# A change to a kernel

A Trainium2 kernel in Tile. Each change is traced through the code before it is run; then its result is given, and at the end why.

## The inputs

From the reference program:

~~~python
kernel_name = 'mk_flamingo_gated_d2_seqx_r4_b9f3e1'
~~~

The reference program's inputs, by name, type and shape:

~~~text
x: float32 [32, 112, 256]
ctx_512: float32 [32, 375, 128]
g_xattn: float32 [2]
g_ffn: float32 [2]
L0_xattn_Wq: float32 [256, 256]
L0_xattn_bq: float32 [256]
L0_xattn_Wk: float32 [128, 256]
L0_xattn_bk: float32 [256]
L0_xattn_Wv: float32 [128, 256]
L0_xattn_bv: float32 [256]
L0_xattn_Wo: float32 [256, 256]
L0_xattn_bo: float32 [256]
L0_ffn_wf: float32 [256, 256]
L0_ffn_uf: float32 [256, 256]
L0_ffn_bf: float32 [256]
L0_ffn_wi: float32 [256, 256]
L0_ffn_ui: float32 [256, 256]
L0_ffn_bi: float32 [256]
L0_ffn_wc: float32 [256, 256]
L0_ffn_uc: float32 [256, 256]
L0_ffn_bc: float32 [256]
L0_ffn_wo: float32 [256, 256]
L0_ffn_uo: float32 [256, 256]
L0_ffn_bo: float32 [256]
L0_ffn_in_c: float32 [256]
L1_xattn_Wq: float32 [256, 1024]
L1_xattn_Wk: float32 [128, 1024]
L1_xattn_Wv: float32 [128, 1024]
L1_xattn_Wo: float32 [1024, 256]
L1_xattn_bo: float32 [256]
L1_ffn_centroids: float32 [64, 256]
L1_ffn_expert_biases: float32 [64]
L1_ffn_Ws_up: float32 [256, 128]
L1_ffn_Ws_down: float32 [128, 256]
L1_ffn_W_up: float32 [64, 256, 128]
L1_ffn_W_down: float32 [64, 128, 256]
~~~

## The kernel

This version passes the check below. Parts that the changes do not touch are left out, as marked.

~~~python
from contextlib import ExitStack
import concourse.bass as bass
import concourse.tile as tile
from concourse import mybir
from concourse._compat import with_exitstack
from concourse.masks import make_identity
F32 = mybir.dt.float32
BF16 = mybir.dt.bfloat16
I32 = mybir.dt.int32
AF = mybir.ActivationFunctionType
ALU = mybir.AluOpType
AX = mybir.AxisListType
PSUM = bass.MemoryType.PSUM
DRAM = bass.MemoryType.DRAM
B, S, D = 32, 112, 256
LKV, DC = 375, 128
NH = 16
KC, NKC = 125, 3
G = 4
NG = B // G
GT = G * S
# ... lines 22 to 29 stand in the diff
EPS = 1e-5
REPLACED = -3.0e38
C_BQ, C_BK, C_BV, C_INC, C_BG = 0, 2, 4, 6, 8
R_BO0, R_BOF, R_BO1, R_EB, R_G = 0, 256, 512, 768, 832
NROW = 836
@with_exitstack
def flamingo_kernel(ctx: ExitStack, tc: tile.TileContext, a: dict, out: bass.AP):
    nc = tc.nc
    const = ctx.enter_context(tc.tile_pool(name="const", bufs=1))
    ident = const.tile([128, 128], F32, tag="ident", name="ident")
    make_identity(nc, ident)
    eps = const.tile([S, 1], F32, tag="eps", name="eps")
    nc.gpsimd.memset(eps, EPS)
    cols = const.tile([128, 14], F32, tag="cols", name="cols")
    nc.sync.dma_start(cols, a["cols"])
    rows = const.tile([S, NROW], F32, tag="rows", name="rows")
    nc.sync.dma_start(rows, a["rows"].partition_broadcast(S))
    tg = const.tile([S, 4], F32, tag="tg", name="tg")
    nc.scalar.activation(tg, rows[:, R_G : R_G + 4], AF.Tanh)
# ... lines 49 to 55 stand in the diff
        earlier, ones[:S, :S], [[1, S]], ALU.is_gt, 0.0, base=0, channel_multiplier=-1
# ... lines 57 to 66 stand in the diff
    nc.vector.tensor_copy(e_col, e_col32)
    place32 = const.tile([S, G, TOPK], I32, tag="place32", name="place32")
    nc.gpsimd.iota(place32, [[S * TOPK, G], [1, TOPK]], base=0, channel_multiplier=TOPK)
# ... lines 70 to 76 stand in the diff
    nc.sync.dma_start(cent, a["centT"].rearrange("(c p) e -> p c e", p=128))
    dram = ctx.enter_context(tc.tile_pool(name="dram", bufs=1, space=DRAM))
    xrows = dram.tile([E * NT, PW], F32, tag="xrows", name="xrows")
    yrows = dram.tile([NT * TOPK, D], F32, tag="yrows", name="yrows")
    def disjoint(group, ins):
        tc.declare_no_dep(ins.ins, group=group, reason="other rows")
# ... lines 83 to 88 stand in the diff
        st = small.tile([S, 6], F32, tag="bn", name=f"bn_{b}")
        nc.vector.bn_stats(st, xs[b // G][:, b % G, :])
        nc.vector.bn_aggr(stats[:, b, :], st)
    def inverse_std(tag):
        sd = small.tile([S, B], F32, tag="sd", name=f"sd_{tag}", bufs=1)
        nc.scalar.activation(sd, stats[:, :, 1], AF.Sqrt, bias=eps)
        rstd = small.tile([S, B], F32, tag="rstd", name=f"rstd_{tag}", bufs=2)
        nc.vector.reciprocal(rstd, sd)
        return rstd
    def normed_T(g, rstd, dst, psum, tag, pool=None, ptag="mm"):
        xn = (pool or work).tile([S, G, D], F32, tag="xn", name=f"xn_{tag}_{g}")
        for j in range(G):
            b = g * G + j
            nc.vector.tensor_scalar(
                xn[:, j, :], xs[g][:, j, :], stats[:, b, 0:1], rstd[:, b : b + 1],
                ALU.subtract, ALU.mult,
            )
        for c in range(2):
            pt = psum.tile([128, GT], F32, tag=ptag, name=f"ptx_{tag}_{g}_{c}")
            for j in range(G):
                nc.tensor.transpose(
                    pt[:, j * S : (j + 1) * S], xn[:, j, c * 128 : (c + 1) * 128], ident[:S, :S]
                )
            nc.vector.tensor_copy(dst[:, c, :], pt)
    def add_gated(b, branch, gate):
        xb = xs[b // G][:, b % G, :]
        nc.vector.scalar_tensor_tensor(xb, branch, tg[:, gate : gate + 1], xb, ALU.mult, ALU.add)
        row_stats(b)
    def output_rows(pools, tag, b, oT, w, nchunk, bias, gate):
        po = pools["ps_m"].tile([S, D], F32, tag="mm", name=f"po_{tag}_{b}")
        for c in range(nchunk):
            nc.tensor.matmul(
                po, oT[:, c, :], w[:, c, :], start=(c == 0), stop=(c == nchunk - 1)
            )
# ... lines 123 to 202 stand in the diff
            )
            nc.vector.tensor_tensor(
                pick, pick, w[:, j, :].unsqueeze(1).to_broadcast([S, TOPK, E]), ALU.mult
            )
            nc.vector.tensor_reduce(row[:, j, P_W : P_W + 8], pick, AX.X, ALU.add)
            nc.vector.tensor_scalar(
                row[:, j, P_SLOT : P_SLOT + 8], slots[:, j, :], -1.0, None, ALU.add
            )
            nc.vector.tensor_scalar(at[:, j, :], slots[:, j, :], -1.0, None, ALU.add)
            for k in range(TOPK):
                disjoint("xrows", nc.gpsimd.indirect_dma_start(
                    out=xrows[:, :],
                    out_offset=bass.IndirectOffsetOnAxis(ap=at[:, j, k : k + 1], axis=0),
                    in_=row[:, j, :], in_offset=None,
                    bounds_check=E * NT - 1, oob_is_err=False,
                ))
            yield
    with ExitStack() as att:
        cpool = att.enter_context(tc.tile_pool(name="ctxT", bufs=1))
        cts = [cpool.tile([DC, G, LKV], F32, tag=f"c{g}", name=f"c{g}") for g in range(NG)]
        with ExitStack() as ph:
            wp = ph.enter_context(tc.tile_pool(name="w0", bufs=1))
            wq = wp.tile([128, 2, NH, 32], F32, tag="wq", name="wq0")
            wk = wp.tile([DC, NH, 32], F32, tag="wk", name="wk0")
            wv = wp.tile([DC, 2 * D], F32, tag="wv", name="wv0")
            wo = wp.tile([128, 2, D], F32, tag="wo", name="wo0")
            with tc.tile_pool(name="w0in", bufs=1) as wi:
                wq_in = wi.tile([128, 2, D], F32, tag="wq", name="wq0_in")
                wk_in = wi.tile([DC, D], F32, tag="wk", name="wk0_in")
                nc.sync.dma_start(
                    xs[0], a["x"][0:G].rearrange("b s d -> s b d")
# ... lines 234 to 237 left out
                bq = wp.tile([128, 2, 2], F32, tag="bq", name="bq0")
                bk = wp.tile([128, 2, 2], F32, tag="bk", name="bk0")
                nc.vector.memset(bq, 0.0)
                nc.vector.memset(bk, 0.0)
                for dst, col in ((bk, C_BK), (bq, C_BQ)):
                    for i in range(4):
                        for r in range(2):
                            lo = 64 * r + 16 * i
                            nc.scalar.dma_start(
                                dst[32 * i : 32 * i + 16, :, r],
# ... lines 248 to 259 left out
            for g in range(1, NG):
                nc.sync.dma_start(
                    xs[g], a["x"][g * G : (g + 1) * G].rearrange("b s d -> s b d")
                )
                nc.sync.dma_start(cts[g], a["ctxT"][:, g * G : (g + 1) * G, :])
            one = wp.tile([128, 1], F32, tag="one", name="one0")
            nc.vector.tensor_reduce(
                one, ident.rearrange("p (a j) -> p j a", j=32)[:, 16, :], AX.X, ALU.add
# ... lines 268 to 270 left out
            nc.vector.tensor_tensor(bk4, bk4, one.to_broadcast([128, 4]), ALU.add)
            vs = []
            for i in range(2):
                v = wp.tile([KC, NKC, NH, 32], F32, tag=f"v{i}", name=f"v0_{i}")
# ... lines 275 to 283 left out
            kvp = ph.enter_context(tc.tile_pool(name="kv0", bufs=2))
            ps_s = ph.enter_context(tc.tile_pool(name="ps_s0", bufs=5, space=PSUM))
            ps_m = ph.enter_context(tc.tile_pool(name="ps_m0", bufs=3, space=PSUM))
            xTs, qps, kTs, qas, pTs, outs = {}, {}, {}, {}, {}, {}
            def rstd0(g):
                t0 = g * G
                for b in range(t0, t0 + G):
                    row_stats(b)
                rs = small.tile([S, G], F32, tag="rs", name=f"rs0_{g}")
# ... lines 293 to 295 left out
            def turned0(g, rs):
                xT = xTs[g] = kvp.tile([128, 2, GT], F32, tag="xT", name=f"xTa_{g}", bufs=1)
# ... lines 298 to 303 left out
                for c in range(2):
                    pt = ps_m.tile([128, GT], F32, tag="mm", name=f"ptx_a0_{g}_{c}")
# ... lines 306 to 314 left out
                pq = ps_m.tile([128, GT], F32, tag="mm", name=f"pq0_{g}_{i}")
# ... lines 316 to 326 left out
                pk = ps_m.tile([128, LKV], F32, tag="mm", name=f"pk0_{n}")
# ... lines 328 to 334 left out
                pv = ps_m.tile([KC, 2, NH // 2, 16], F32, tag="mm", name=f"pv0_{b}_{kc}")
# ... lines 336 to 343 left out
            def quad(n, js, m, ks):
                if 0 <= n < 4 * B:
                    b, g, j0 = n // 4, n % 4, n // 4 % G * S
# ... lines 347 to 370 left out
            def with_max(n):
                b, g, j0 = n // 4, n % 4, n // 4 % G * S
                pm = ps_m.tile([128, S], F32, tag="mm", name=f"pm0_{n}")
# ... lines 374 to 380 left out
            def values_of(n):
# ... lines 382 to 386 left out
                po = ps_m.tile([128, S], F32, tag="mm", name=f"pav0_{n}")
# ... lines 388 to 394 left out
            def divided(b):
                oU = outs[b]
                pn = ps_m.tile([S, NH, 32], F32, tag="mm", name=f"pn_{b}")
# ... lines 398 to 401 left out
                on = outs[b] = kvp.tile([S, NH, 16], F32, tag="on", name=f"on_{b}")
# ... lines 403 to 405 left out
            def turned_back(b):
                on = outs[b].rearrange("p h j -> p (h j)")
                pb = ps_m.tile([128, 2, S], F32, tag="mm", name=f"pb0_{b}")
# ... lines 409 to 423 left out
            rs = None
            for n in range(4 * B + 6):
# ... lines 426 to 436 left out
                if b // G + 1 < NG and b % G == 1 and g == 3:
                    rs = rstd0(b // G + 1)
# ... lines 439 to 448 left out
        with ExitStack() as ph:
            wp = ph.enter_context(tc.tile_pool(name="wr", bufs=1))
# ... lines 451 to 463 left out
            ps_g = ph.enter_context(tc.tile_pool(name="ps_g", bufs=2, space=PSUM))
            ps_m = ph.enter_context(tc.tile_pool(name="ps_mr", bufs=2, space=PSUM))
            rstd = inverse_std("r")
            xTs = []
            def norm_r(g):
                xT = wp.tile([128, 2, GT], F32, tag=f"xT{g}", name=f"xTr_{g}")
                normed_T(g, rstd, xT, ps_m, "r")
                xTs.append(xT)
            def from_x(t):
                ps = []
                for q in range(3):
                    pg = ps_g.tile([128, 2, S], F32, tag=f"g{q}", name=f"pg{q}_{t}")
                    for m in range(2):
                        for k in range(2):
                            nc.tensor.matmul(
                                pg[:, m, :], wg[:, k, q * D + m * 128 : q * D + m * 128 + 128],
# ... lines 480 to 482 left out
                    ps.append(pg)
                return ps
            cT = rp.tile([128, 2, S], F32, tag="c", name="c_init")
            nc.vector.tensor_copy(
                cT, cols[:, C_INC : C_INC + 2].unsqueeze(2).to_broadcast([128, 2, S])
# ... lines 488 to 490 left out
            for t in range(B):
                if t % G == 0 and t // G + 1 < NG:
                    norm_r(t // G + 1)
                gates = []
                for q in range(3):
                    for m in range(2):
                        for k in range(2):
                            nc.tensor.matmul(
                                ps[q][:, m, :],
                                ug[:, k, q * D + m * 128 : q * D + m * 128 + 128], cT[:, k, :],
                                start=False, stop=(m == 1 and k == 1), skip_group_check=True,
                            )
                    gt = rp.tile([128, 2, S], F32, tag=f"gate{q}", name=f"gate{q}_{t}")
                    for m in range(2):
                        nc.scalar.activation(
                            gt[:, m, :], ps[q][:, m, :], AF.Tanh if q == 0 else AF.Sigmoid,
                            bias=cols[:, C_BG + 2 * q + m : C_BG + 2 * q + m + 1],
                        )
                    gates.append(gt)
                if t + 1 < B:
                    ps = from_x(t + 1)
                tanh_g, sig_i, sig_f = gates
                nc.vector.tensor_tensor(tanh_g, tanh_g, sig_i, ALU.mult)
                nc.vector.tensor_tensor(sig_f, sig_f, cT, ALU.mult)
                cT = rp.tile([128, 2, S], F32, tag="c", name=f"c_{t}")
                nc.vector.tensor_tensor(cT, tanh_g, sig_f, ALU.add)
            pc = ps_m.tile([S, D], F32, tag="mm", name="pc")
            for k in range(2):
                nc.tensor.matmul(pc, cT[:, k, :], uot[:, k, :], start=(k == 0), stop=(k == 1))
            cterm = rp.tile([S, D], F32, tag="cterm", name="cterm", bufs=1)
            nc.vector.tensor_tensor(cterm, pc, rows[:, R_BOF : R_BOF + D], ALU.add)
            for t in range(B):
                po = ps_m.tile([S, D], F32, tag="mm", name=f"ph_{t}")
                for k in range(2):
                    nc.tensor.matmul(
                        po, xTs[t // G][:, k, (t % G) * S : (t % G + 1) * S], wot[:, k, :],
                        start=(k == 0), stop=(k == 1),
                    )
                h = work.tile([S, D], F32, tag="t", name=f"h_{t}")
                nc.vector.tensor_tensor(h, po, cterm, ALU.add)
                nc.scalar.activation(h, h, AF.Tanh)
                add_gated(t, h, 2)
        with ExitStack() as ph:
            wp = ph.enter_context(tc.tile_pool(name="w1", bufs=1))
            wq = wp.tile([128, 2, INNER], F32, tag="wq", name="wq1")
            wk = wp.tile([DC, INNER], F32, tag="wk", name="wk1")
            wv = wp.tile([DC, INNER], F32, tag="wv", name="wv1")
            wo = wp.tile([128, 8, D], F32, tag="wo", name="wo1")
            nc.sync.dma_start(wq, a["wq1"].rearrange("(c p) m -> p c m", p=128))
            nc.sync.dma_start(wk, a["wk1"])
            nc.sync.dma_start(wv, a["wv1"])
            nc.sync.dma_start(wo, a["wo1"].rearrange("(c p) m -> p c m", p=128))
            pp = ph.enter_context(tc.tile_pool(name="p1", bufs=2))
            kvp = ph.enter_context(tc.tile_pool(name="kv1", bufs=2))
# ... lines 545 to 554 stand in the diff
                normed_T(g, rstd, xTs[g], ps_m, "a1")
            def queries1(h, c):
                if c == 0:
                    qTs[h] = kvp.tile([128, 8, 2 * S], F32, tag="qT", name=f"qT1_{h}")
                xT, t0 = xTs[h // 2], h % 2 * 2 * S
                pq = ps_m.tile([128, 2 * S], F32, tag="mm", name=f"pq1_{h}_{c}")
                for k in range(2):
                    nc.tensor.matmul(
                        pq, wq[:, k, c * 128 : (c + 1) * 128], xT[:, k, t0 : t0 + 2 * S],
                        start=(k == 0), stop=(k == 1),
                    )
                nc.vector.tensor_scalar(qTs[h][:, c, :], pq, 0.125, None, ALU.mult)
            def keys1(n, i):
                if n >= N:
                    return
# ... lines 570 to 572 left out
                pk = ps_m.tile([128, LKV], F32, tag="mm", name=f"pk1_{n}_{i}")
# ... lines 574 to 577 left out
                nc.scalar.copy(kTs[n][:, i, :], pk)
            def values1(n, lo, m):
                if n >= N:
# ... lines 581 to 585 left out
                pv = ps_m.tile([KC, m, 256], F32, tag="mm", name=f"pv1_{n}_{lo}")
# ... lines 587 to 593 left out
                else:
                    nc.scalar.copy(vs[n][:, lo : lo + m, :], pv)
            def scores1(n):
                if n >= N:
                    return
                b, g = n // 4, n % 4
                kT, qT, j0 = kTs[n], qTs[b // 2], b % 2 * S
                p = pp.tile([S, G, LKV], F32, tag="p", name=f"p_a1_{n}")
                nmax = small.tile([S, 4], F32, tag="nmax", name=f"nmax_a1_{n}")
                tot = small.tile([S, 4], F32, tag="tot", name=f"tot_a1_{n}")
                ps[n] = p, tot
                for j in range(4):
                    i, r0 = j // 2, 64 * (j % 2)
                    sc = ps_s.tile([S, LKV], F32, tag="s", name=f"ps_a1_{n}_{j}")
                    nc.tensor.matmul(
                        sc, qT[r0 : r0 + 64, 2 * g + i, j0 : j0 + S], kT[r0 : r0 + 64, i, :],
                        start=True, stop=True,
                    )
                    nc.vector.tensor_reduce(nmax[:, j : j + 1], sc, AX.X, ALU.max, negate=True)
                    nc.scalar.activation(
                        p[:, j, :], sc, AF.Exp,
                        bias=nmax[:, j : j + 1], accum_out=tot[:, j : j + 1],
                    )
            def normal1(n):
                if n >= N:
                    return
                p, tot = ps[n]
                inv = small.tile([S, 4], F32, tag="inv", name=f"inv_a1_{n}")
                nc.vector.reciprocal(inv, tot)
                for j in range(4):
                    nc.vector.tensor_scalar(
                        p[:, j, :], p[:, j, :], inv[:, j : j + 1], None, ALU.mult
                    )
            def turn1(n, kc):
                if not 0 <= n < N:
# ... lines 629 to 632 left out
                pt = ps_m.tile([KC, 4 * S], F32, tag="mm", name=f"pt_a1_{n}_{kc}")
                for j in range(4):
                    nc.tensor.transpose(
                        pt[:, j * S : (j + 1) * S], p[:, j, kc * KC : (kc + 1) * KC],
                        ident[:S, :S],
                    )
                if kc:
                    nc.scalar.copy(pTs[n][:, kc, :], pt)
                else:
                    nc.vector.tensor_copy(pTs[n][:, kc, :], pt)
            def values_of(n):
                if not 0 <= n < N:
                    return
                b, g = n // 4, n % 4
                pT, v = pTs.pop(n), vs.pop(n)
                if g == 0:
                    outs[b] = kvp.tile([128, 8, S], F32, tag="oT", name=f"oT1_{b}")
                po = ps_m.tile([128, 2, S], F32, tag="mm", name=f"pav1_{n}")
                for i in range(2):
                    for kc in range(NKC):
                        for r in range(2):
                            j = 2 * i + r
                            nc.tensor.matmul(
                                po[64 * r : 64 * r + 64, i, :], v[:, kc, 64 * j : 64 * j + 64],
                                pT[:, kc, j * S : (j + 1) * S],
                                start=(kc == 0), stop=(kc == NKC - 1),
                            )
                nc.vector.tensor_copy(outs[b][:, 2 * g : 2 * g + 2, :], po)
            def output1(n):
                if not 0 <= n < N:
                    return
                b, g = n // 4, n % 4
                if g == 0:
                    pos[b] = ps_o.tile([S, D], F32, tag="o", name=f"po_a1_{b}")
                for c in (2 * g, 2 * g + 1):
                    nc.tensor.matmul(
                        pos[b], outs[b][:, c, :], wo[:, c, :], start=(c == 0), stop=(c == 7)
                    )
                if g == 3:
                    t = work.tile([S, D], F32, tag="t", name=f"to_a1_{b}")
# ... lines 673 to 680 stand in the diff
            turned1(0)
            for c in range(8):
                queries1(0, c)
            for i in range(2):
                keys1(0, i)
            values1(0, 0, 2)
            values1(0, 2, 1)
            for n in range(N + 3):
                scores1(n)
                values_of(n - 2)
                output1(n - 3)
                keys1(n + 1, 0)
                turn1(n - 1, 0)
                values1(n + 1, 0, 2)
                turn1(n - 1, 1)
                normal1(n)
                keys1(n + 1, 1)
                turn1(n - 1, 2)
                values1(n + 1, 2, 1)
                h, c = n // 8 + 1, n % 8
                if h < B // 2:
                    if c == 0 and h % 2 == 0:
                        turned1(h // 2)
# ... lines 704 to 722 stand in the diff
    ps_x = moe.enter_context(tc.tile_pool(name="ps_x", bufs=2, space=PSUM))
# ... lines 724 to 820 stand in the diff
            first[:, 2 * n : 2 * n + 2].unsqueeze(2).to_broadcast([128, 2, 8]), ALU.is_equal,
        )
        both = small.tile([128, 2, 2, 8], F32, tag="both", name=f"both_{n}")
        nc.vector.tensor_tensor(
# ... lines 825 to 837 stand in the diff
        for i in range(2):
            for k in range(2):
# ... lines 840 to 897 stand in the diff
        if n == 0:
            rows_in(0)
            rows_in(1)
        if n + 2 < N:
            rows_in(n + 2)
        if n < N:
            turned(n)
        if 0 <= n - 1 < N:
            up(n - 1)
        if 0 <= n - 2 < N:
            hidden_turned(n - 2)
        if 0 <= n - 3 < N:
            down(n - 3)
    order.close()
    moe.close()
    ep = ctx.enter_context(tc.tile_pool(name="sum", bufs=3))
    for b in range(B):
        y = ep.tile([S, TOPK, D], F32, tag="y8", name=f"y8_{b}")
        nc.sync.dma_start(
            y, yrows[b * S * TOPK : (b + 1) * S * TOPK, :].rearrange("(p k) d -> p k d", k=TOPK)
        )
        nc.vector.tensor_tensor(y[:, 0:4], y[:, 0:4], y[:, 4:8], ALU.add)
        nc.vector.tensor_tensor(y[:, 0:2], y[:, 0:2], y[:, 2:4], ALU.add)
        nc.vector.tensor_tensor(y[:, 0], y[:, 0], y[:, 1], ALU.add)
        xb = xs[b // G][:, b % G, :]
        nc.vector.scalar_tensor_tensor(xb, y[:, 0], tg[:, 3:4], xb, ALU.mult, ALU.add)
        if b % G == G - 1:
            g = b // G
            nc.scalar.dma_start(out[g * G : (g + 1) * G].rearrange("b s d -> s b d"), xs[g])
def kernel(**inputs):
# ... lines 928 to 937 left out
    arrays = {
# ... lines 939 to 943 left out
        "rows": np.concatenate(
# ... lines 945 to 948 left out
        "wv0": wv0.reshape(DC, 2 * D),
# ... lines 950 to 959 left out
        "ws_up": i["L1_ffn_Ws_up"],
        "ws_down": i["L1_ffn_Ws_down"],
        "w_up": i["L1_ffn_W_up"].reshape(E, 2, 128, F).transpose(2, 0, 1, 3),
# ... lines 963 to 966 left out
    aps = {
        k[3:]: nc.dram_tensor(k, v.shape, mybir.dt.from_np(v.dtype), kind="ExternalInput").ap()
        for k, v in arrays.items()
    }
    out = nc.dram_tensor("out", (B, S, D), F32, kind="ExternalOutput").ap()
# ... lines 972 to 974 left out
~~~

## The check

Each version is built for the chip and then run in the instruction-level simulator with its race detector on. The run must end, and the outputs must be finite and agree with the reference within bounds. A version can fail by a data race, a semaphore race, a deadlock, NaN or inf, wrong values, a read of memory that it has not written, or a refusal by the build. The simulator fills memory that was never written with NaN and refuses most reads of bytes that still belong to an earlier tile. Tile gives a tile its slot at its first write; tiles of one tag take their slots in the order in which the code first writes them, while other ready work may be reordered; a deadlock over slots is found when the kernel is built.

## Change 1, to the kernel above

~~~diff
--- before.py
+++ after.py
@@ -22,8 +22,7 @@
 INNER = 1024
 E, F, TOPK = 64, 128, 8
 NT = B * S
-NBLK = (NT * TOPK + 127 * E) // 128
-NBLK += NBLK % 2
+NBLK = NT * TOPK // 128
 EW = 2 * F + D
 P_SLOT, P_W, P_DST, PW = D, D + 8, D + 16, D + 24
 NOWHERE = 1.0e6
@@ -49,7 +48,7 @@
     stats = const.tile([S, B, 2], F32, tag="stats", name="stats")
     ones = const.tile([128, 128], F32, tag="ones", name="ones")
     nc.gpsimd.memset(ones, 1.0)
-    ones16 = const.tile([S, S], BF16, tag="ones16", name="ones16")
+    ones16 = const.tile([S, 128], BF16, tag="ones16", name="ones16")
     nc.gpsimd.memset(ones16, 1.0)
     earlier = const.tile([S, S], F32, tag="earlier", name="earlier")
     nc.gpsimd.affine_select(
@@ -57,10 +56,16 @@
     )
     earlier16 = const.tile([S, S], BF16, tag="earlier16", name="earlier16")
     nc.vector.tensor_copy(earlier16, earlier)
-    e_row32 = const.tile([S, E], I32, tag="e_row32", name="e_row32")
-    nc.gpsimd.iota(e_row32, [[NT, E]], base=1, channel_multiplier=0)
+    count = const.tile([128, NBLK + 1], I32, tag="count", name="count")
+    nc.gpsimd.iota(count, [[128, NBLK + 1]], base=0, channel_multiplier=0)
+    steps = const.tile([128, NBLK + 1], F32, tag="steps", name="steps")
+    nc.vector.tensor_copy(steps, count)
+    e_row32 = const.tile([128, E], I32, tag="e_row32", name="e_row32")
+    nc.gpsimd.iota(e_row32, [[NT, E]], base=0, channel_multiplier=0)
+    e_row128 = const.tile([128, E], F32, tag="e_row128", name="e_row128")
     e_row = const.tile([S, E], F32, tag="e_row", name="e_row")
-    nc.vector.tensor_copy(e_row, e_row32)
+    nc.vector.tensor_copy(e_row128, e_row32)
+    nc.vector.tensor_scalar(e_row, e_row128[:S], 1.0, None, ALU.add)
     e_col32 = const.tile([128, 1], I32, tag="e_col32", name="e_col32")
     nc.gpsimd.iota(e_col32, [[0, 1]], base=0, channel_multiplier=1)
     e_col = const.tile([128, 1], F32, tag="e_col", name="e_col")
@@ -70,7 +75,7 @@
     place = const.tile([S, G, TOPK], F32, tag="place", name="place")
     nc.vector.tensor_copy(place, place32)
     seen = const.tile([S, G + 1, E], BF16, tag="seen", name="seen")
-    nc.vector.memset(seen[:, G, :], 0.0)
+    nc.vector.memset(seen[:, 0, :], 0.0)
     half = const.tile([S, G], F32, tag="half", name="half")
     nc.gpsimd.memset(half, -0.5)
     cent = const.tile([128, 2, E], F32, tag="cent", name="cent")
@@ -83,6 +88,12 @@
         tc.add_to_no_dep_group(group, ins.ins)
     xs = [const.tile([S, G, D], F32, tag=f"x{g}", name=f"x{g}") for g in range(NG)]
     small = ctx.enter_context(tc.tile_pool(name="small", bufs=4))
+    routes = ExitStack()
+    rtp = routes.enter_context(tc.tile_pool(name="route", bufs=1, side="right"))
+    su = rtp.tile([128, 2, F], F32, tag="su", name="su")
+    nc.gpsimd.dma_start(su, a["ws_up"].rearrange("(c p) f -> p c f", p=128))
+    sdn = rtp.tile([F, D], F32, tag="sdn", name="sdn")
+    nc.gpsimd.dma_start(sdn, a["ws_down"])
     attention = ExitStack()
     work = attention.enter_context(tc.tile_pool(name="work", bufs=2))
     def row_stats(b):
@@ -123,80 +134,97 @@
         t = work.tile([S, D], F32, tag="t", name=f"to_{tag}_{b}")
         nc.vector.tensor_tensor(t, po, rows[:, bias : bias + D], ALU.add)
         add_gated(b, t, gate)
-    def route(g, pool, psum):
-        t0 = g * G
-        rs = small.tile([S, G], F32, tag="rs", name=f"rs_{g}")
-        nc.gpsimd.tensor_scalar(rs, stats[:, t0 : t0 + G, 1], EPS, None, ALU.add)
-        nc.gpsimd.tensor_tensor(rs, rs, half, ALU.pow)
-        row = pool.tile([S, G, PW], F32, tag="row", name=f"row_{g}")
-        for j in range(G):
+    routed = [0]
+    def route(t0, n, pool, psum):
+        g, j0 = t0 // G, t0 % G
+        rs = small.tile([S, n], F32, tag="rs", name=f"rs_{t0}")
+        nc.gpsimd.tensor_scalar(rs, stats[:, t0 : t0 + n, 1], EPS, None, ALU.add)
+        nc.gpsimd.tensor_tensor(rs, rs, half[:, :n], ALU.pow)
+        row = pool.tile([S, n, PW], F32, tag="row", name=f"row_{t0}")
+        for j in range(n):
             nc.vector.tensor_scalar(
-                row[:, j, :D], xs[g][:, j, :], stats[:, t0 + j, 0:1], rs[:, j : j + 1],
+                row[:, j, :D], xs[g][:, j0 + j, :], stats[:, t0 + j, 0:1], rs[:, j : j + 1],
                 ALU.subtract, ALU.mult,
             )
         nc.gpsimd.tensor_scalar(
-            row[:, :, P_DST : P_DST + 8], place, float(g * GT * TOPK), None, ALU.add
+            row[:, :, P_DST : P_DST + 8], place[:, :n], float(t0 * S * TOPK), None, ALU.add
         )
         yield
-        xT = pool.tile([128, 2, GT], F32, tag="xTr", name=f"xTr_{g}", bufs=1)
+        xT = pool.tile([128, 2, n * S], F32, tag="xTr", name=f"xTr_{t0}")
         for c in range(2):
-            pt = psum.tile([128, GT], F32, tag="mm", name=f"ptr_{g}_{c}")
-            for j in range(G):
+            pt = psum.tile([128, n * S], F32, tag="mm", name=f"ptr_{t0}_{c}")
+            for j in range(n):
                 nc.tensor.transpose(
                     pt[:, j * S : (j + 1) * S], row[:, j, c * 128 : (c + 1) * 128], ident[:S, :S]
                 )
             nc.vector.tensor_copy(xT[:, c, :], pt)
         yield
-        pa = psum.tile([S, G, E], F32, tag="mm", name=f"pa_{g}")
-        for j in range(G):
+        pa = psum.tile([S, n, E], F32, tag="mm", name=f"pa_{t0}")
+        for j in range(n):
             for k in range(2):
                 nc.tensor.matmul(
                     pa[:, j, :], xT[:, k, j * S : (j + 1) * S], cent[:, k, :],
                     start=(k == 0), stop=(k == 1),
                 )
         def mat(name, dtype=F32):
-            return pool.tile([S, G, E], dtype, tag=name, name=f"{name}_{g}", bufs=1)
+            return pool.tile([S, n, E], dtype, tag=name, name=f"{name}_{t0}")
         w, biased, rest, chosen, slot = (
             mat("w"), mat("biased"), mat("rest"), mat("chosen", BF16), mat("slot")
         )
         nc.scalar.activation(w, pa, AF.Exp, scale=-1.0)
         nc.vector.tensor_tensor(
-            biased, pa, rows[:, R_EB : R_EB + E].unsqueeze(1).to_broadcast([S, G, E]), ALU.add
+            biased, pa, rows[:, R_EB : R_EB + E].unsqueeze(1).to_broadcast([S, n, E]), ALU.add
         )
         yield
+        pu = psum.tile([F, n * S], F32, tag="mm", name=f"pu_{t0}")
+        for k in range(2):
+            nc.tensor.matmul(pu, su[:, k, :], xT[:, k, :], start=(k == 0), stop=(k == 1))
+        hs = pool.tile([F, n * S], F32, tag="hs", name=f"hs_{t0}")
+        nc.scalar.activation(hs, pu, AF.Tanh, scale=0.5)
+        nc.vector.scalar_tensor_tensor(hs, hs, 1.0, pu, ALU.add, ALU.mult)
         nc.vector.tensor_scalar(w, w, 1.0, None, ALU.add)
         nc.vector.reciprocal(w, w)
-        top = small.tile([S, G, TOPK], F32, tag="top", name=f"top_{g}")
-        for j in range(G):
+        top = small.tile([S, n, TOPK], F32, tag="top", name=f"top_{t0}")
+        for j in range(n):
             nc.vector.max(top[:, j, :], biased[:, j, :])
             nc.vector.match_replace(rest[:, j, :], top[:, j, :], biased[:, j, :], REPLACED)
         nc.vector.tensor_tensor(chosen, rest, biased, ALU.not_equal)
         nc.vector.tensor_tensor(w, w, chosen, ALU.mult)
-        nc.gpsimd.tensor_copy(seen[:, 0, :], seen[:, G, :])
-        for j in range(G):
+        nc.gpsimd.tensor_copy(seen[:, 0, :], seen[:, routed[0], :])
+        for j in range(n):
             nc.gpsimd.tensor_tensor(
                 seen[:, j + 1, :], seen[:, j, :], chosen[:, j, :], ALU.add
             )
+        routed[0] = n
         yield
-        tot = small.tile([S, G], F32, tag="wtot", name=f"wtot_{g}")
+        for j in range(0, n, 2):
+            m = min(2, n - j)
+            po = psum.tile([S, m, D], F32, tag="mm", name=f"pos_{t0}_{j}")
+            for i in range(m):
+                nc.tensor.matmul(
+                    po[:, i, :], hs[:, (j + i) * S : (j + i + 1) * S], sdn, start=True, stop=True
+                )
+            xb = xs[g][:, j0 + j : j0 + j + m, :]
+            nc.vector.scalar_tensor_tensor(xb, po, tg[:, 3:4], xb, ALU.mult, ALU.add)
+        tot = small.tile([S, n], F32, tag="wtot", name=f"wtot_{t0}")
         nc.vector.tensor_reduce(tot, w, AX.X, ALU.add)
-        nc.vector.tensor_scalar(tot, tot, 1e-8, None, ALU.add)
+        nc.vector.tensor_scalar(tot, tot, 1e-8, 2.0, ALU.add, ALU.mult)
         nc.vector.reciprocal(tot, tot)
-        nc.vector.tensor_tensor(w, w, tot.unsqueeze(2).to_broadcast([S, G, E]), ALU.mult)
-        pr = psum.tile([S, G, E], F32, tag="mm", name=f"pr_{g}")
-        for j in range(G):
+        nc.vector.tensor_tensor(w, w, tot.unsqueeze(2).to_broadcast([S, n, E]), ALU.mult)
+        pr = psum.tile([S, n, E], F32, tag="mm", name=f"pr_{t0}")
+        for j in range(n):
             nc.tensor.matmul(pr[:, j, :], earlier16, chosen[:, j, :], start=True, stop=False)
-            nc.tensor.matmul(pr[:, j, :], ones16, seen[:, j, :], start=False, stop=True)
+            nc.tensor.matmul(pr[:, j, :], ones16[:, :S], seen[:, j, :], start=False, stop=True)
         nc.vector.tensor_tensor(
-            slot, pr, e_row.unsqueeze(1).to_broadcast([S, G, E]), ALU.add
+            slot, pr, e_row.unsqueeze(1).to_broadcast([S, n, E]), ALU.add
         )
         nc.vector.tensor_tensor(slot, slot, chosen, ALU.mult)
         yield
-        slots = small.tile([S, G, TOPK], F32, tag="slots", name=f"slots_{g}")
-        at = small.tile([S, G, TOPK], I32, tag="at", name=f"at_{g}")
-        for j in range(G):
+        slots = small.tile([S, n, TOPK], F32, tag="slots", name=f"slots_{t0}")
+        at = small.tile([S, n, TOPK], I32, tag="at", name=f"at_{t0}")
+        for j in range(n):
             nc.vector.max(slots[:, j, :], slot[:, j, :])
-            pick = pool.tile([S, TOPK, E], F32, tag="pick", name=f"pick_{g}_{j}")
+            pick = pool.tile([S, TOPK, E], F32, tag="pick", name=f"pick_{t0}_{j}")
             nc.vector.tensor_tensor(
                 pick, slot[:, j, :].unsqueeze(1).to_broadcast([S, TOPK, E]),
                 slots[:, j, :].unsqueeze(2).to_broadcast([S, TOPK, E]), ALU.is_equal,
@@ -545,10 +573,11 @@
             ps_s = ph.enter_context(tc.tile_pool(name="ps_s1", bufs=4, space=PSUM))
             ps_m = ph.enter_context(tc.tile_pool(name="ps_m1", bufs=3, space=PSUM))
             ps_o = ph.enter_context(tc.tile_pool(name="ps_o1", bufs=1, space=PSUM))
-            rtp = ph.enter_context(tc.tile_pool(name="route", bufs=1))
+            nc.gpsimd.tensor_scalar(sdn, sdn, 0.5, None, ALU.mult)
             rstd = inverse_std("a1")
             xTs, qTs, kTs, vs, ps, pTs, outs, pos = {}, {}, {}, {}, {}, {}, {}, {}
             routing = []
+            parts = {**{b: G for b in range(G - 1, B - G, G)}, B - 3: 2, B - 1: 2}
             N = 4 * B
             def turned1(g):
                 xTs[g] = kvp.tile([128, 2, GT], F32, tag="xT", name=f"xTb_{g}", bufs=1)
@@ -673,8 +702,8 @@
                     nc.vector.tensor_tensor(t, pos.pop(b), rows[:, R_BO1 : R_BO1 + D], ALU.add)
                     add_gated(b, t, 1)
                     del outs[b]
-                    if b % G == G - 1:
-                        routing.append(route(b // G, rtp, ps_m))
+                    if b in parts:
+                        routing.append(route(b + 1 - parts[b], parts[b], rtp, ps_m))
             ph.enter_context(tc.manual_schedule(engines={
                 nc.tensor.engine, nc.vector.engine, nc.scalar.engine,
             }))
@@ -704,19 +733,16 @@
                     queries1(h, c)
                 for r in routing:
                     next(r, None)
-            for _ in routing[-1]:
-                pass
+            for r in routing:
+                for _ in r:
+                    pass
     attention.close()
     moe = ExitStack()
     wp = moe.enter_context(tc.tile_pool(name="we", bufs=1))
-    su = wp.tile([128, 2, F], F32, tag="su", name="su")
-    sdn = wp.tile([F, D], F32, tag="sdn", name="sdn")
-    nc.sync.dma_start(su, a["ws_up"].rearrange("(c p) f -> p c f", p=128))
-    nc.sync.dma_start(sdn, a["ws_down"])
     wall = wp.tile([128, E * EW], F32, tag="wall", name="wall")
     w_of = wall.rearrange("p (e c) -> p e c", c=EW)
     for i in range(0, E, 8):
-        nc.scalar.dma_start(
+        nc.sync.dma_start(
             w_of[:, i : i + 8, : 2 * F], a["w_up"][:, i : i + 8].rearrange("p e k f -> p e (k f)")
         )
         nc.scalar.dma_start(w_of[:, i : i + 8, 2 * F :], a["w_down"][:, i : i + 8])
@@ -724,97 +750,84 @@
     ps_h = moe.enter_context(tc.tile_pool(name="ps_h", bufs=2, space=PSUM))
     ps_v = moe.enter_context(tc.tile_pool(name="ps_v", bufs=2, space=PSUM))
     ps_y = moe.enter_context(tc.tile_pool(name="ps_y", bufs=2, space=PSUM))
-    w_at = wp.tile([128, NBLK], I32, tag="w_at", name="w_at")
-    x_at = wp.tile([128, NBLK], I32, tag="x_at", name="x_at")
-    first = wp.tile([128, NBLK], F32, tag="first", name="first")
-    nowhere = wp.tile([128, NBLK], F32, tag="nowhere", name="nowhere")
-    tables = ExitStack()
-    ep = tables.enter_context(tc.tile_pool(name="tables", bufs=1))
-    count = ep.tile([128, NBLK], I32, tag="count", name="count")
-    nc.gpsimd.iota(count, [[128, NBLK]], base=0, channel_multiplier=0)
-    steps = ep.tile([128, NBLK], F32, tag="steps", name="steps")
-    nc.vector.tensor_copy(steps, count)
-    pc = ps_x.tile([E, 1], F32, tag="x", name="pc_n")
-    nc.tensor.matmul(pc, seen[:, G, :], ones16[:, 0:1], start=True, stop=True)
-    n_e = ep.tile([E, 1], F32, tag="n_e", name="n_e")
-    nc.vector.tensor_copy(n_e, pc)
-    above = ep.tile([E, NT // 128], F32, tag="above", name="above", bufs=1)
-    nc.vector.tensor_scalar(above, steps[:E, : NT // 128], n_e, None, ALU.is_lt)
-    blocks = ep.tile([E, 1], F32, tag="blocks", name="blocks", bufs=1)
-    nc.vector.tensor_reduce(blocks, above, AX.X, ALU.add)
-    pb = ps_x.tile([E, 1], F32, tag="x", name="pb_before")
-    nc.tensor.matmul(pb, earlier[:E, :E], blocks, start=True, stop=True)
-    before = ep.tile([E, 2], F32, tag="before", name="before", bufs=1)
-    nc.vector.tensor_copy(before[:, 0:1], pb)
-    nc.vector.tensor_tensor(before[:, 1:2], before[:, 0:1], blocks, ALU.add)
-    nc.vector.tensor_scalar(before, before, 128.0, None, ALU.mult)
-    is_e = ep.tile([E, NBLK], F32, tag="is_e", name="is_e", bufs=1)
-    past = ep.tile([E, NBLK], F32, tag="past", name="past", bufs=1)
-    nc.vector.tensor_scalar(is_e, steps[:E], before[:, 0:1], None, ALU.is_ge)
-    nc.vector.tensor_scalar(past, steps[:E], before[:, 1:2], None, ALU.is_ge)
-    nc.vector.tensor_tensor(is_e, is_e, past, ALU.subtract)
-    base = ep.tile([E, 4], F32, tag="base", name="base")
-    nc.vector.tensor_scalar(base[:, 0:1], e_col[:E], float(EW), None, ALU.mult)
-    nc.vector.tensor_scalar(base[:, 1:2], e_col[:E], float(NT), None, ALU.mult)
-    nc.vector.tensor_copy(base[:, 2:3], before[:, 0:1])
-    nc.vector.tensor_copy(base[:, 3:4], n_e)
-    of = []
-    for i in range(4):
-        wide = ep.tile([E, 128], F32, tag=f"wide{i}", name=f"wide_{i}")
-        nc.vector.tensor_scalar(wide, ones[:E], base[:, i : i + 1], None, ALU.mult)
-        pg = ps_x.tile([128, NBLK], F32, tag="x", name=f"pg_{i}")
-        nc.tensor.matmul(pg, wide, is_e, start=True, stop=True)
-        if i == 0:
-            nc.vector.tensor_copy(w_at, pg)
-        else:
-            t = ep.tile([128, NBLK], F32, tag=f"of{i}", name=f"of_{i}")
-            nc.vector.tensor_copy(t, pg)
-            of.append(t)
-    region, start, n_of = of
-    nc.vector.tensor_tensor(start, steps, start, ALU.subtract)
-    nc.vector.tensor_scalar(first, n_of, -128.0, None, ALU.add)
-    nc.vector.tensor_tensor(first, first, start, ALU.min)
-    nc.vector.tensor_scalar(first, first, 0.0, None, ALU.max)
-    pos = ep.tile([128, NBLK], F32, tag="pos", name="pos")
-    nc.vector.tensor_scalar(pos, first, e_col, None, ALU.add)
-    nc.vector.tensor_tensor(first, first, region, ALU.add)
-    nc.vector.tensor_copy(x_at, first)
-    nc.vector.tensor_scalar(first, first, e_col, None, ALU.add)
-    nc.vector.tensor_tensor(start, pos, start, ALU.is_lt)
-    nc.vector.tensor_tensor(nowhere, pos, n_of, ALU.is_ge)
-    nc.vector.tensor_tensor(nowhere, nowhere, start, ALU.max)
-    nc.vector.tensor_scalar(nowhere, nowhere, NOWHERE + 1, -1.0, ALU.mult, ALU.add)
-    tables.close()
-    shared = ExitStack()
-    ep = shared.enter_context(tc.tile_pool(name="shared", bufs=2))
-    rstd = inverse_std("e")
-    for g in range(NG):
-        xT = ep.tile([128, 2, GT], F32, tag="xT", name=f"xTe_{g}", bufs=1)
-        normed_T(g, rstd, xT, ps_x, "e", ep, "x")
-        pu = ps_h.tile([F, GT], F32, tag="h", name=f"pu_{g}")
-        for k in range(2):
-            nc.tensor.matmul(pu, su[:, k, :], xT[:, k, :], start=(k == 0), stop=(k == 1))
-        h = ep.tile([F, GT], F32, tag="hs", name=f"hs_{g}")
-        nc.scalar.activation(h, pu, AF.Sigmoid)
-        nc.vector.tensor_tensor(h, pu, h, ALU.mult)
-        for j in range(0, G, 2):
-            po = ps_y.tile([S, 2, D], F32, tag="y", name=f"pos_{g}_{j}")
-            for i in range(2):
-                nc.tensor.matmul(
-                    po[:, i, :], h[:, (j + i) * S : (j + i + 1) * S], sdn, start=True, stop=True
-                )
-            xb = xs[g][:, j : j + 2, :]
-            nc.vector.scalar_tensor_tensor(xb, po, tg[:, 3:4], xb, ALU.mult, ALU.add)
-    shared.close()
-    ep = moe.enter_context(tc.tile_pool(name="blocks", bufs=2))
+    w_at = wp.tile([1, NBLK], I32, tag="w_at", name="w_at")
+    x_at = wp.tile([1, NBLK], I32, tag="x_at", name="x_at")
+    first = wp.tile([128, E + NBLK], F32, tag="first", name="first")
+    nowhere = wp.tile([128, E + NBLK], F32, tag="nowhere", name="nowhere")
+    own = wp.tile([128, E + NBLK, 2], F32, tag="own", name="own")
+    dst32 = wp.tile([128, E + NBLK], I32, tag="dst32", name="dst32")
+    total = seen[:, routed[0], :]
+    with tc.tile_pool(name="tables", bufs=1) as ep:
+        pc = ps_x.tile([E, 1], F32, tag="x", name="pc_n")
+        nc.tensor.matmul(pc, total, ones16[:, 0:1], start=True, stop=True)
+        n_e = ep.tile([E, 1], F32, tag="n_e", name="n_e")
+        nc.vector.tensor_copy(n_e, pc)
+        pn = ps_x.tile([128, E], F32, tag="x", name="pn_e")
+        nc.tensor.matmul(pn, ones16, total, start=True, stop=True)
+        nc.vector.tensor_scalar(nowhere[:, :E], pn, e_col, None, ALU.is_le)
+        nc.vector.tensor_scalar(first[:, :E], e_row128, e_col, None, ALU.add)
+        above = ep.tile([E, NT // 128 - 1], F32, tag="above", name="above")
+        nc.vector.tensor_scalar(above, steps[:E, 1 : NT // 128], n_e, None, ALU.is_lt)
+        blocks = ep.tile([E, 1], F32, tag="blocks", name="blocks")
+        nc.vector.tensor_reduce(blocks, above, AX.X, ALU.add)
+        pb = ps_x.tile([E, 1], F32, tag="x", name="pb_before")
+        nc.tensor.matmul(pb, earlier[:E, :E], blocks, start=True, stop=True)
+        before = ep.tile([E, 2], F32, tag="before", name="before")
+        nc.vector.tensor_copy(before[:, 0:1], pb)
+        nc.vector.tensor_tensor(before[:, 1:2], before[:, 0:1], blocks, ALU.add)
+        nc.vector.tensor_scalar(before, before, 128.0, None, ALU.mult)
+        is_e = ep.tile([E, NBLK], F32, tag="is_e", name="is_e")
+        past = ep.tile([E, NBLK], F32, tag="past", name="past")
+        nc.vector.tensor_scalar(is_e, steps[:E, :NBLK], before[:, 0:1], None, ALU.is_ge)
+        nc.vector.tensor_scalar(past, steps[:E, :NBLK], before[:, 1:2], None, ALU.is_ge)
+        nc.vector.tensor_tensor(is_e, is_e, past, ALU.subtract)
+        base = ep.tile([E, 4], F32, tag="base", name="base")
+        nc.vector.tensor_scalar(base[:, 0:1], e_col[:E], float(EW), None, ALU.mult)
+        nc.vector.tensor_scalar(base[:, 1:2], e_col[:E], float(NT), None, ALU.mult)
+        nc.vector.tensor_copy(base[:, 2:3], before[:, 0:1])
+        nc.vector.tensor_copy(base[:, 3:4], n_e)
+        of = []
+        for i in range(4):
+            wide = ep.tile([E, 128], F32, tag=f"wide{i}", name=f"wide_{i}")
+            nc.vector.tensor_scalar(wide, ones[:E], base[:, i : i + 1], None, ALU.mult)
+            pg = ps_x.tile([128, NBLK], F32, tag="x", name=f"pg_{i}")
+            nc.tensor.matmul(pg, wide, is_e, start=True, stop=True)
+            if i == 0:
+                nc.vector.tensor_copy(w_at, pg[0:1, :])
+            else:
+                t = ep.tile([128, NBLK], F32, tag=f"of{i}", name=f"of_{i}")
+                nc.vector.tensor_copy(t, pg)
+                of.append(t)
+        region, start, n_of = of
+        nc.vector.tensor_tensor(start, steps[:, 1:], start, ALU.subtract)
+        at = first[:, E:]
+        nc.vector.tensor_scalar(at, n_of, -128.0, None, ALU.add)
+        nc.vector.tensor_tensor(at, at, start, ALU.min)
+        nc.vector.tensor_scalar(at, at, 0.0, None, ALU.max)
+        pos = ep.tile([128, NBLK], F32, tag="pos", name="pos")
+        nc.vector.tensor_scalar(pos, at, e_col, None, ALU.add)
+        nc.vector.tensor_tensor(at, at, region, ALU.add)
+        nc.vector.tensor_copy(x_at, at[0:1, :])
+        nc.vector.tensor_scalar(at, at, e_col, None, ALU.add)
+        nc.vector.tensor_tensor(start, pos, start, ALU.is_lt)
+        nc.vector.tensor_tensor(nowhere[:, E:], pos, n_of, ALU.is_ge)
+        nc.vector.tensor_tensor(nowhere[:, E:], nowhere[:, E:], start, ALU.max)
+        nc.vector.tensor_scalar(nowhere, nowhere, NOWHERE + 1, -1.0, ALU.mult, ALU.add)
+    routes.close()
+    ep = moe.enter_context(tc.tile_pool(name="blocks", bufs=2, side="right"))
     live = {}
     def rows_in(n):
         x = ep.tile([128, 2, PW], F32, tag="xblk", name=f"xblk_{n}", bufs=4)
         for i in range(2):
-            at = nc.sync.value_load(
-                x_at[0:1, 2 * n + i : 2 * n + i + 1], min_val=0, max_val=E * NT - 128
-            )
-            nc.sync.dma_start(x[:, i, :], xrows[bass.ds(at, 128), :])
+            e = 2 * n + i
+            if e < E:
+                at = e * NT
+                nc.sync.dma_start(x[:, i, :], xrows[at : at + 128, :])
+            else:
+                at = nc.sync.value_load(
+                    x_at[0:1, e - E : e - E + 1], min_val=0, max_val=E * NT - 128
+                )
+                nc.sync.dma_start(x[:, i, :], xrows[bass.ds(at, 128), :])
         mine = small.tile([128, 2, 8], F32, tag="mine", name=f"mine_{n}")
         nc.vector.tensor_tensor(
             mine, x[:, :, P_SLOT : P_SLOT + 8],
@@ -825,13 +838,13 @@
             both, x[:, :, P_W : P_W + 16].rearrange("p i (a k) -> p i a k", k=8),
             mine.unsqueeze(2).to_broadcast([128, 2, 2, 8]), ALU.mult,
         )
-        own = small.tile([128, 2, 2], F32, tag="own", name=f"own_{n}", bufs=8)
-        nc.vector.tensor_reduce(own, both, AX.X, ALU.add)
+        nc.vector.tensor_reduce(own[:, 2 * n : 2 * n + 2, :], both, AX.X, ALU.add)
         dst = small.tile([128, 2], F32, tag="dst", name=f"dst_{n}")
-        nc.vector.tensor_tensor(dst, own[:, :, 1], nowhere[:, 2 * n : 2 * n + 2], ALU.max)
-        dst32 = small.tile([128, 2], I32, tag="dst32", name=f"dst32_{n}", bufs=8)
-        nc.vector.tensor_scalar(dst32, dst, NOWHERE, None, ALU.min)
-        live[n] = [x, own, dst32]
+        nc.vector.tensor_tensor(
+            dst, own[:, 2 * n : 2 * n + 2, 1], nowhere[:, 2 * n : 2 * n + 2], ALU.max
+        )
+        nc.vector.tensor_scalar(dst32[:, 2 * n : 2 * n + 2], dst, NOWHERE, None, ALU.min)
+        live[n] = [x]
     def turned(n):
         x = live[n][0]
         px = ps_x.tile([128, 2, 2, 128], F32, tag="x", name=f"px_{n}")
@@ -840,58 +853,68 @@
                 nc.tensor.transpose(px[:, i, k, :], x[:, i, k * 128 : (k + 1) * 128], ident)
         xT = ep.tile([128, 2, 2, 128], F32, tag="xbT", name=f"xbT_{n}")
         nc.scalar.copy(xT, px)
-        live[n].append(xT)
+        live[n] = [xT]
     def up(n):
-        own, xT = live[n][1], live[n][3]
+        xT = live[n][0]
         ph = ps_h.tile([128, 2, F], F32, tag="h", name=f"ph_{n}")
         ats = []
         for i in range(2):
+            e = 2 * n + i
+            if e < E:
+                for k in range(2):
+                    nc.tensor.matmul(
+                        ph[:, i, :], w_of[:, e, k * F : (k + 1) * F], xT[:, i, k, :],
+                        start=(k == 0), stop=(k == 1),
+                    )
+                ats.append(e * EW + 2 * F)
+                continue
             at = nc.tensor.value_load(
-                w_at[0:1, 2 * n + i : 2 * n + i + 1], min_val=0, max_val=(E - 1) * EW
-            )
-            ats.append(at)
+                w_at[0:1, e - E : e - E + 1], min_val=0, max_val=(E - 1) * EW
+            )
+            ats.append(at + 2 * F)
             for k in range(2):
                 nc.tensor.matmul(
                     ph[:, i, :], xT[:, i, k, :], wall[:, bass.ds(at + k * F, F)],
                     start=(k == 0), stop=(k == 1),
                 )
-        s = ep.tile([128, 2, F], F32, tag="s", name=f"s_{n}")
-        nc.scalar.activation(s, ph, AF.Sigmoid)
         h = ep.tile([128, 2, F], F32, tag="h", name=f"h_{n}")
-        for i in range(2):
-            nc.vector.scalar_tensor_tensor(
-                h[:, i, :], ph[:, i, :], own[:, i, 0:1], s[:, i, :], ALU.mult, ALU.mult
-            )
-        live[n] += [h, ats]
+        nc.scalar.activation(h, ph, AF.Tanh, scale=0.5)
+        nc.vector.scalar_tensor_tensor(h, h, 1.0, ph, ALU.add, ALU.mult)
+        live[n] = [h, ats]
     def hidden_turned(n):
-        h = live[n][4]
+        if 2 * n < E:
+            return
+        h = live[n][0]
         pv = ps_v.tile([F, 2, 128], F32, tag="v", name=f"pv_{n}")
         for i in range(2):
             nc.tensor.transpose(pv[:, i, :], h[:, i, :], ident)
         hT = ep.tile([F, 2, 128], F32, tag="hT", name=f"hT_{n}")
         nc.vector.tensor_copy(hT, pv)
-        live[n].append(hT)
+        live[n][0] = hT
     def down(n):
-        _, _, dst32, _, _, ats, hT = live.pop(n)
+        hT, ats = live.pop(n)
         py = ps_y.tile([128, 2, D], F32, tag="y", name=f"py_{n}")
         for i in range(2):
             nc.tensor.matmul(
-                py[:, i, :], hT[:, i, :], wall[:, bass.ds(ats[i] + 2 * F, D)],
-                start=True, stop=True,
+                py[:, i, :], hT[:, i, :], wall[:, bass.ds(ats[i], D)], start=True, stop=True
             )
         y = ep.tile([128, 2, D], F32, tag="yblk", name=f"yblk_{n}", bufs=4)
-        if n % 2:
-            nc.scalar.copy(y, py)
-        else:
-            nc.vector.tensor_copy(y, py)
+        nc.scalar.activation(
+            y[:, 0, :], py[:, 0, :], AF.Copy, scale=own[:, 2 * n, 0:1]
+        )
+        nc.vector.tensor_scalar(
+            y[:, 1, :], py[:, 1, :], own[:, 2 * n + 1, 0:1], None, ALU.mult
+        )
         for i in range(2):
             disjoint("yrows", nc.gpsimd.indirect_dma_start(
                 out=yrows[:, :],
-                out_offset=bass.IndirectOffsetOnAxis(ap=dst32[:, i : i + 1], axis=0),
+                out_offset=bass.IndirectOffsetOnAxis(
+                    ap=dst32[:, 2 * n + i : 2 * n + i + 1], axis=0
+                ),
                 in_=y[:, i, :], in_offset=None,
                 bounds_check=NT * TOPK - 1, oob_is_err=False,
             ))
-    N = NBLK // 2
+    N = (E + NBLK) // 2
     order = ExitStack()
     order.enter_context(tc.manual_schedule(engines={nc.tensor.engine, nc.sync.engine}))
     for n in range(N + 3):
~~~

### Trace

1. Hunks in order.
   - `NBLK` drops from 288 to 28672/128 = 224. `ones16` widens to 128 columns.
   - `count` and `steps` move to `const` with 225 columns. `e_row128` is new. The zero slice of `seen` moves from index G to 0.
   - Pool `route` opens early with `side="right"`, holding `su` and `sdn`.
   - `route(t0, n, ...)` takes part groups and runs the shared expert (`pu`, `hs`, `po`). `sdn` is halved. `parts` sets the split, and every generator is drained.
   - `we` gets `w_at`/`x_at` on one partition, and `first`, `nowhere`, `own`, `dst32` over 288 columns.
   - `tables` runs before `routes.close()`. The first 64 blocks have static addresses, `hidden_turned` skips a transpose for them, and the expert weight is applied in `down`.

2. Does `parts` cover every batch? `range(3, 28, 4)` gives 3..27, each with 4 batches (0 to 27). Key 29 gives `route(28, 2)` and key 31 gives `route(30, 2)`. All 32 are covered once. `j0` is 0 for t0=28 and 2 for t0=30, inside `xs[7]`. `place[:, :n] + t0*S*TOPK` gives the right token rows.

3. Can two live routes corrupt single slots or `seen`? Output for b is traced at tick 4b+3+3. Route 24 starts at tick 114 and runs five segments through 118, then scatters at 119, 120, 121, 122. Route 28 starts at 122 and is later in the list, so its new `row` follows the last use of route 24's `row`. Its sixth and seventh segments fall at 127 and 128. Route 30 starts at 130 and is finished by the drain. The `seen` update (fourth segment) and its matmul reads (fifth) are adjacent in one route with no other route's update between.

4. `seen` values: `routed[0]` starts at 0, so the first copy is slice 0 onto itself, zeroed by the memset. Later routes copy slice 4, route 28 copies slice 4, and route 30 copies slice 2. The final `total` is slice 2. Per-partition counts reach at most 32, exact in BF16.

5. Shared expert: `hs = (tanh(pu/2)+1)*pu` is twice silu, and `sdn` is halved once. That multiply is traced after its DMA and before every route, and Tile orders the pair. `xs` is changed in the fifth segment, after `row` took its copy in the first. `stats` were taken in `add_gated`. The slices touched belong only to routed batches. `pos` is [112, 2, 256] F32, exactly one bank. The stt has one PSUM tensor input, which VectorE may take.

6. PSUM slots in the ordered phase: `mm` has 3 slots. In the fourth segment `pu` is read by ScalarE and VectorE immediately; in the fifth each `po` is consumed before the next. No PE instruction needs a slot whose reader is behind a later PE result. The question closes.

7. Routing tables. With n_e = 300, `above` compares 128, 256, 384... with 300 and counts 2, plus the static block: 3 in all. The sum of ceil(n_e/128)-1 is at most 224, so the dynamic slots suffice. For the first dynamic block of an expert, `steps[:, 1:] - 128*before` is 128; the next is 256. The last starts at min(172, 256) = 172, and rows below 256 are masked by `pos < start`. Each row goes out once. Static rows use `pn <= p` for the mask and e*NT+p for the match, which equals `slots-1` because `e_row` carries the +1. Unused blocks get n_of = 0, address 0 and a full mask. Both halves of `first` and `nowhere` are written before `rows_in`.

8. Static blocks in `up`: lhsT is the expert's [128, 128] weight chunk and rhs is xT, so `ph[:, i, :]` is [F, tokens]. `down` then uses h directly as lhsT. A dynamic block makes [tokens, F] and is transposed. `2 * n < E` selects n=0..31 in both functions, since 64 is even. `ats` holds `e*EW + 2F`, or `at + 2F`, matching the removed addition. Weights: `tot` is doubled, so w/2 times 2·silu is right.

9. Could the longer life of `h` deadlock? At iteration 20, `up(19)` writes h_19 and needs the slot of h_17, read by `down(17)` later in that iteration. The PE queue holds `ph_19` matmuls, then `down(17)`. `ph_19` needs ph_17 freed, which h_17's own producers did. h_19 simply waits on ScalarE for `down(17)`. At iteration 34, `hidden_turned(32)` needs h_32, whose slot came from h_30 after `down(30)` in iteration 33; `down(31)` then follows. At 143 the pattern is the ordinary one. No cycle appears.

10. Space in `tables`, in bytes.
   - `const`: 42592, of which `xs` is 32768, `rows` 3360, and `count` plus `steps` 1856.
   - `small`: 3584 from its printed tags.
   - `we`: 131072+896+896+1152+1152+2304+1152 = 138624.
   - `route`: 4480+3584+4096+512+1792+2048+1024+1024 = 18560.
   - `tables`: 7680.
   The sum over these is 211040. The Trainium skill's SBUF page gives about 208 KiB usable. On the printed tiles the margin is about 1,800 bytes. With `blocks` (25344) replacing the last two, the total is 207552. Attention 1 comes to about 184800 from visible tiles alone. Attention 0 now also carries the 18560, and its `kv0` tiles are partly left out, so that total cannot be formed.

11. `xrows` rows past n_e: a static block reads 128 rows even when n_e < 128. The previous code also read past n_e for 1 to 127 and masked such rows with `nowhere`. The new case is n_e = 0, formerly with no block. The mean is 448 per expert, so an empty one is not indicated, but the drawn data are not visible. For masked rows the target is out of bounds.

12. DRAM order: static `xrows` reads follow the scatters through Tile's tracking, since the no-dep group holds only the scatters. `yrows` writes are to distinct rows by step 7. `own` and `dst32` columns are written in `rows_in(n)` before `down(n)`.

13. The riskiest new access is the static first-block read, closed by `nowhere[:, :E]` from `pn`. Residual risks are space in the partly unprinted first phase and an empty expert. Neither is shown to fail, so the forecast is a pass.

Verdict before the run: it passes the check (chance of passing: 77 in 100).

### Result

The version passed the check. It also gave the right result on a Trainium2 chip.

## Why change 1 passed

A near version deadlocked:

~~~text
DeadlockException: Deadlock detected!
Tile row_30_22596 (needed by I-22598, InstTensorScalarPtr from kernel.py::149) is waiting for a slot of tag 'row' of pool 'route' (bufs=1); all of that tag's slots are held by row_28_22226.
Tile pt_a1_126_2_22654 (needed by I-22655, InstMatmult from kernel.py::664) is waiting for a slot of tag 'mm' of pool 'ps_m1' (bufs=3); all of that tag's slots are held by pav1_125_22618, pt_a1_126_0_22636, pt_a1_126_1_22642.
If the tiles on a line above must be live at the same time, raise bufs= for their tag or give some of them another tag.
  line 995, in kernel: with tile.TileContext(nc) as tc:
~~~

From that version to this one:

~~~diff
--- before.py
+++ after.py
@@ -578,5 +578,5 @@
             xTs, qTs, kTs, vs, ps, pTs, outs, pos = {}, {}, {}, {}, {}, {}, {}, {}
             routing = []
-            parts = {**{b: G for b in range(G - 1, B - G, G)}, B - 3: 2, B - 2: 1, B - 1: 1}
+            parts = {**{b: G for b in range(G - 1, B - G, G)}, B - 3: 2, B - 1: 2}
             N = 4 * B
             def turned1(g):
@@ -734,5 +734,5 @@
                 for r in routing:
                     next(r, None)
-            for r in routing[-2:]:
+            for r in routing:
                 for _ in r:
                     pass
~~~

The place most easily broken is the one `row` slot: pool `route` is opened with bufs=1, and several routes can be live. `output1(n - 3)` starts a route for batch b in iteration 4b+6, and each iteration then advances every generator once. `route(28, 2)` writes `row_28` in iteration 122 and uses it until its seventh segment, in iteration 128. The line `B - 3: 2, B - 1: 2` delays the next route to iteration 130, so `row_30` is first written after `row_28` is done. Earlier, `row_24` has its last scatter in iteration 122, traced before `row_28` because route 24 stands first in `routing`.

The near version had `B - 2: 1, B - 1: 1`. Its route at batch 30 began in iteration 126, with two segments of `row_28` still untraced. The message names that pair: `row_30_22596` waits for a slot held by `row_28_22226`. VectorE is in `manual_schedule`, so the later Vector work on `row_28` stood behind the Vector write of `row_30`. The second line, `pt_a1_126_2_22654` short of an `mm` slot, is likely the consequence, since `pav1_125` and `pt_a1_126_0` are emptied by Vector copies. The rule on slots comes from the message and the check's text. Widening the drain to all of `routing` looks inert here: route 28 is already finished.

The trace in hindsight. The forecast was right. Step 3 decided it, with iterations 114 to 122 for route 24, 122 to 128 for route 28, and 130 for route 30; all recount correctly. Step 10 has a false total: "With `blocks` (25344) replacing the last two, the total is 207552". Its own terms give 42592+3584+138624+25344 = 210144, still below about 208 KiB. The result settles the open doubts on space, including the first attention phase, whose sum rested on left-out lines, and on an empty expert for the inputs used.

To carry over. When generators sharing single-buffer tags are started at new points of an ordered loop, count for each pair the iteration of the older tile's last use against that of the newer tile's first write.
